# A change to a kernel

A Trainium2 kernel in raw Bass. Each change is traced through the code before it is run; then its result is given, and at the end why.

## The kernel

This version passes the check below. Parts that the changes do not touch are left out, as marked.

~~~python
from collections import namedtuple
from contextlib import ExitStack
import concourse.bass as bass
from concourse import mybir
F32 = mybir.dt.float32
BF16 = mybir.dt.bfloat16
I32 = mybir.dt.int32
ACT = mybir.ActivationFunctionType
ALU = mybir.AluOpType
AX = mybir.AxisListType
P = 128
EPS = 1e-5
_ATTN = ("x", "M_init", "eta_w", "eta_b", "alpha_w", "alpha_b", "gate_w", "gate_b", "vg_w1", "vg_w2")
_FFN = ("Wq", "bq", "Wk", "bk", "Wv", "bv", "Wo", "bo", "router_w", "router_b", "W1", "b1", "W2", "b2",
        "ln1_g", "ln1_b", "ln2_g", "ln2_b")
Inputs = namedtuple("Inputs", _ATTN + _FFN)
def column(ap):
# ... lines 18 to 24 stand in the diff
    NCH = S // CH
    HALVES = P // CH
    TPB = S // P
    CW = CH + 1
# ... lines 29 to 34 stand in the diff
            return ctx.enter_context(nc.sbuf_tensor(name, shape, dt))
        def sem(name):
            return ctx.enter_context(nc.semaphore(name))
        xhat = sb("xhat", [P, B, NCH, CW])
        key = sb("key", [P, B, NCH])
        mt = sb("mt", [P, B, D])
        coef_keep = sb("coef_keep", [P, NCH, B])
        coef_err = sb("coef_err", [P, NCH, B])
        w1t = sb("w1t", [P, D])
        w2t = sb("w2t", [P, D])
        minit_t = sb("minit_t", [P, D])
        with ExitStack() as c2:
            def sb2(name, shape, dt=F32):
# ... lines 48 to 78 stand in the diff
            stat_done = sem2("stat_done")
            mean_done = sem2("mean_done")
# ... lines 81 to 113 stand in the diff
                    act.dma_start(raw_w[:, n, :], w).then_inc(w_in, 16)
# ... lines 115 to 140 stand in the diff
            @block.gpsimd
            def _(pool):
                pool.memset(ident[:], 0.0).then_inc(consts, 1)
# ... lines 144 to 268 stand in the diff
                return c3.enter_context(nc.sbuf_tensor(name, shape, dt))
            def sems(name):
                return [c3.enter_context(nc.semaphore(f"{name}{g}")) for g in range(G)]
            y = sb3("y", [P, G, GB, CH])
            hid = sb3("hid", [P, G, GB * CH])
# ... lines 274 to 287 left out
            ps_y = [c3.enter_context(nc.psum_tensor(f"ps_y{g}", [P, 2, 512], F32)) for g in range(G)]
            ps_h = [c3.enter_context(nc.psum_tensor(f"ps_h{g}", [P, 512], F32)) for g in range(G)]
            ps_v = [c3.enter_context(nc.psum_tensor(f"ps_v{g}", [P, 512], F32)) for g in range(G)]
            start_done = c3.enter_context(nc.semaphore("start_done"))
# ... lines 292 to 299 left out
            HB = GB // 2
# ... lines 301 to 307 left out
            def at(c):
                return slice(c, c + 1) if c.__class__ is int else bass.ds(c, 1)
            @block.tensor
            def _(pe):
                pe.wait_ge(start_done, 2)
                def body(c, first, last):
                    for g in range(G):
                        if not first:
                            pe.wait_ge(mt_done[g], c * GB)
                        for b in range(GB):
                            mm = pe.matmul(ps_y[g][:, b // HB, (b % HB) * CW:(b % HB + 1) * CW], mt[:, g * GB + b, :],
# ... lines 319 to 336 left out
                    def spread(g):
                        pe.wait_ge(diag_done[g], c + 1)
                        for k in range(2):
                            mm = pe.matmul(ps_y[g][:, k, :], ones[:],
                                           diag[:, g, k * HB:(k + 1) * HB, :].rearrange("p b d -> p (b d)"),
                                           start=True, stop=True)
                            mm.then_inc(spread_mm[g], 1)
# ... lines 344 to 351 left out
                def body(c, first, last):
                    if not first:
                        for g in range(G):
                            for b in range(GB):
                                act.wait_ge(mt_done[g], c * GB + (b + 1 - GB))
                                if b >= 2:
                                    act.wait_ge(ssq_done[g], c * GB + (b - 1 - GB))
                                act.activation(sq[:, g, b % 2, :], mt[:, g * GB + b, :], ACT.Square,
                                               accum_out=ssq[:, g, b:b + 1]).then_inc(ssq_done[g], 1)
                    for g in range(G):
                        act.wait_ge(h_mm[g], c + 1)
                        if not first:
                            act.wait_ge(v_mm[g], c)
                        act.activation(hid[:, g], ps_h[g][:], ACT.Silu).then_inc(h_done[g], 1)
# ... lines 366 to 369 left out
                def body(c, first, last):
                    if not first:
                        for g in range(G):
                            pool.wait_ge(norm_c[g], c)
                            pool.tensor_tensor(norm[:, g], norm2[:, g], half[:], ALU.pow).then_inc(norm_done[g], 1)
                    for g in range(G):
                        if last:
                            continue
                        if not first:
                            pool.wait_ge(scale_done[g], c)
                            pool.tensor_tensor(keep[:, g:g + 1], coef_keep[:, at(c), g * GB:(g + 1) * GB], scale[:, g:g + 1],
                                               ALU.mult).then_inc(keep_done[g], 1)
                            pool.wait_ge(keep_done[g], c)
                            factor = keep[:, g]
                        else:
                            pool.wait_ge(start_done, 2)
                            factor = coef_keep[:, 0, g * GB:(g + 1) * GB]
                        pool.tensor_tensor(mta[:, g * GB:(g + 1) * GB, :], mt[:, g * GB:(g + 1) * GB, :],
                                           factor.rearrange("p (b a) -> p b a", a=1).broadcast_to([P, GB, D]),
                                           ALU.mult).then_inc(mta_done[g], 1)
# ... lines 390 to 392 left out
            def _(dve):
# ... lines 394 to 396 left out
                def body(c, first, last):
# ... lines 398 to 401 left out
                    for g in range(G):
# ... lines 403 to 413 left out
                        if first:
                            dve.tensor_copy(out_y, y_part(g, 0, CH)).then_inc(y_done[g], 1)
                            dve.tensor_copy(out_lead, y_part(g, CH, CW)).then_inc(lead_done[g], 1)
                        else:
# ... lines 418 to 421 left out
                            dve.tensor_tensor(out_lead, y_part(g, CH, CW), s, ALU.mult).then_inc(lead_done[g], 1)
                    def error(g):
                        dve.wait_ge(hs_mm[g], c + 1)
                        dve.wait_ge(lead_done[g], c + 1)
                        dve.scalar_tensor_tensor(out=err[:, g], in0=ps_h[g][:, 0:GB], scalar=1.0 / CH, in1=lead[:, g],
                                                 op0=ALU.mult, op1=ALU.add).then_inc(err_done[g], 1)
                        dve.wait_ge(err_done[g], c + 1)
                        dve.tensor_tensor(err_s[:, g:g + 1], err[:, g:g + 1], coef_err[:, at(c), g * GB:(g + 1) * GB],
                                          ALU.mult).then_inc(errs_done[g], 1)
                        dve.wait_ge(errs_done[g], c + 1)
                        dve.tensor_tensor(diag[:, g], ident[:].rearrange("p (a d) -> p a d", a=1).broadcast_to([P, GB, D]),
                                          err_s[:, g].rearrange("p (b a) -> p b a", a=1).broadcast_to([P, GB, D]),
                                          ALU.mult).then_inc(diag_done[g], 1)
# ... lines 435 to 440 left out
                    def update(g):
# ... lines 442 to 444 left out
                        for b in range(GB):
                            if b % HB == 0:
                                dve.wait_ge(spread_mm[g], c * 2 + (b // HB + 1))
                            dve.scalar_tensor_tensor(
                                out=mt[:, g * GB + b, :], in0=ps_y[g][:, b // HB, (b % HB) * D:(b % HB + 1) * D],
                                scalar=key[:, g * GB + b, at(c)], in1=mta[:, g * GB + b, :],
                                op0=ALU.mult, op1=ALU.add).then_inc(mt_done[g], 1)
                    if not last:
                        for g in range(G):
                            dve.wait_ge(h_done[g], c + 1)
                            dve.tensor_reduce(hsum[:, g], hid[:, g].rearrange("p (b t) -> p b t", t=CH), AX.X, ALU.add)\
                               .then_inc(hsum_done[g], 1)
                        error(0)
                        error(1)
                    outputs(0)
                    if not last:
                        update(0)
# ... lines 462 to 474 stand in the diff
    PROWS = 2 * HROWS
    SHIFTS = 3
    KROWS = PROWS + 2 * SHIFTS
    Q_PARTS = (0, 0, 1, 0, 1, 2)
# ... lines 479 to 481 left out
    VW = 32
    RING = 4
    E = io.W1.shape[0]
# ... lines 485 to 498 left out
        if i.__class__ is int and not valid(i, [d for n, _, d in MISC if n == name][0]):
# ... lines 500 to 503 left out
    def wait(engine, semaphore, value):
        if value.__class__ is not int or value > 0:
            engine.wait_ge(semaphore, value)
            if engine.engine == mybir.EngineType.SP:
                engine.sem_inc(sp_passed, 1)
# ... lines 509 to 516 left out
    def on(i, d):
        return i.__class__ is not int or valid(i, d)
    sp_passed, pool_passed, _ = passed_by
    with ExitStack() as ctx:
        def sb(name, shape, dt=F32):
# ... lines 522 to 531 stand in the diff
        vareps = sb("vareps", [P, T])
        rstd = sb("rstd", [P, T])
        neghalf = sb("neghalf", [P, T])
        z = sb("z", [P, T, D])
        z_t = sb("z_t", [P, S])
        qk = sb("qk", [P, 2, S])
        parts = sb("parts", [P, 3, 2, S], BF16)
        qs = [sb(f"qs{r}", [P, PAIRS, S], BF16) for r in range(2)]
        ks = [sb(f"ks{r}", [P, H, S], BF16) for r in range(2)]
# ... lines 541 to 565 left out
        pos_i = sb("pos_i", [P, T], I32)
        stacks = nc.dram_tensor("stacks", (2, 2, H, TERMS, HD, S), BF16, kind="Internal").ap()
        maxima = nc.dram_tensor("maxima", (2, 2, SHIFTS, PAIRS // 2 * T, P), BF16, kind="Internal").ap()
        ps_s = ctx.enter_context(nc.psum_tensor("ps_s", [P, 2, 2, S], F32))
# ... lines 570 to 576 stand in the diff
        misc_free = sem("misc_free")
        vg_copied = sem("vg_copied")
        stat_done = sem("stat_done")
        vareps_done = sem("vareps_done")
        mean_done = sem("mean_done")
        rstd_done = sem("rstd_done")
# ... lines 583 to 612 left out
        route_step = sem("route_step")
        hot_done = sem("hot_done")
        place_step = sem("place_step")
        pos_done = sem("pos_done")
# ... lines 617 to 623 stand in the diff
        SPILLS = 2 * TERMS * 16
        def tokens(b):
            return slice(b * T, b * T + T) if b.__class__ is int else bass.ds(b * T, T)
        def tile_of(b, t):
            return slice(b * T + t, b * T + t + 1) if b.__class__ is int else bass.ds(b * T + t, 1)
        def seq(b):
            return slice(b, b + 1) if b.__class__ is int else bass.ds(b, 1)
        def by_tile(ap):
            return ap.rearrange("p (t d) -> p t d", d=D)
        def bcast_rows(ap):
# ... lines 634 to 647 stand in the diff
                    own = ks[r][:].rearrange("p (pr hh) t -> p pr hh t", hh=2)
                    sp.dma_start(own[PROWS + SHIFTS * hh:PROWS + SHIFTS * (hh + 1), :, hh, :],
                                 minus[:].rearrange("p (a t) -> p a t", a=1).broadcast_to([SHIFTS, PAIRS, S]))\
                      .then_inc(kconst, 16)
            def spill(b, r):
                for side, order in enumerate((Q_PARTS, K_PARTS)):
# ... lines 654 to 672 left out
            def body(i, r):
                if on(i, 0):
                    wait(sp, msplit_step, 3 * (2 * i + 2))
                    spill_maxima(1)
                if on(i, 1):
                    wait(sp, spilled, SPILLS * (i + 2))
                    wait(sp, qk_mm, i * SLOTS)
                    stack(1 - r, 1, st1_in)
                if on(i, 0):
                    shift(i, r, 1, sh1_in)
                if on(i, 2):
                    wait(sp, split_step, 2 * (i + 3))
                    spill(i + 2, r)
                if on(i, 1):
                    wait(sp, msplit_step, 3 * (2 * i + 3))
                    spill_maxima(0)
                    shift(i + 1, 1 - r, 0, sh0_in)
                if on(i, 2):
                    wait(sp, qk_mm, i * SLOTS + SLOTS // 2)
                    wait(sp, spilled, SPILLS * (i + 3))
                    stack(r, 0, st0_in)
# ... lines 694 to 697 left out
        def _(pe):
# ... lines 699 to 701 left out
            def misc(i, r, name):
                wait(pe, misc_free, uses_before(i, name))
                tiles = [slice(t * P, (t + 1) * P) for t in range(T)]
                if name == "vg":
                    wait(pe, vg_copied, i + 3)
                    for t in tiles:
                        mm = pe.transpose(ps_m[:, t], vg_now[:, t], ident[:])
                elif name == "z":
                    wait(pe, z_done, T * (i + 3))
                    for n, t in enumerate(tiles):
                        mm = pe.transpose(ps_m[:, t], z[:, n, :], ident[:])
                elif name in "qkv":
                    if name == "v":
                        for t in tiles:
                            mm = pe.matmul(ps_m[:, t], z_t[:, t], wv[:], start=True, stop=True)
                    else:
                        mm = pe.matmul(ps_m[:], (wq if name == "q" else wk)[:], z_t[:], start=True, stop=True)
                elif name[:2] == "mx":
                    half = int(name[2])
                    wait(pe, max_done, UNITS * (i + 1) if half else UNITS * (i + 1) + UNITS // 2)
                    mm = pe.transpose(ps_m[0:H // 2 * T, 0:P], mx[:, half, :], ident[:])
                elif name[0] == "o":
                    g = int(name[1])
                    wait(pe, o_done, QUADS * (i - 1) + g + 1 if g == 3 else QUADS * i + g + 1)
                    for t in tiles:
                        mm = pe.transpose(ps_m[:, t], o_t[:, g % 2, t], ident[:])
                elif name == "at":
                    for n, t in enumerate(tiles):
                        mm = pe.transpose(ps_m[:, t], attn[:, n].rearrange("p h d -> p (h d)"), ident[:])
                elif name == "wo":
                    for t in tiles:
                        mm = pe.matmul(ps_m[:, t], a_t[:, t], wo[:], start=True, stop=True)
                elif name == "rk":
                    wait(pe, hot_done, i)
                    ahead = hot[:].rearrange("p t e -> p (t e)")
                    for k in range(T + 1):
                        mm = pe.matmul(ps_m[:, 0:(T + 1) * E], (ones if k else lower)[:],
# ... lines 739 to 1050 left out
def experts_program(nc, io, ident, rows_dram, seg, row_w, block_w, count, passed_by, out):
    B, S, D = io.x.shape
    E, _, F = io.W1.shape
    N = B * S
    NB = N // block_w + E - 1
    T = block_w // P
    FT = F // P
    RING = 3
# ... lines 1059 to 1061 left out
    with ExitStack() as ctx:
        def sb(name, shape, dt=F32):
            return ctx.enter_context(nc.sbuf_tensor("e_" + name, shape, dt))
        def sem(name):
            return ctx.enter_context(nc.semaphore("e_" + name))
# ... lines 1067 to 1077 left out
        first = sb("first", [P, NB])
        table = sb("table", [P, 2, NB], I32)
        work = sb("work", [P, 3, NB])
        neghalf = sb("neghalf", [P, T])
# ... lines 1082 to 1086 left out
        biases = [sb(f"biases{r}", [P, 1, FT + 1]) for r in range(RING)]
# ... lines 1088 to 1093 left out
        vareps = sb("vareps", [P, T])
        rstd = sb("rstd", [P, T])
# ... lines 1096 to 1098 left out
        ps_a = ctx.enter_context(nc.psum_tensor("ps_a", [P, block_w], F32))
        ps_f = ctx.enter_context(nc.psum_tensor("ps_f", [P, FT, block_w], F32))
        ps_y = ctx.enter_context(nc.psum_tensor("ps_y", [P, block_w], F32))
        ps_b = ctx.enter_context(nc.psum_tensor("ps_b", [P, block_w], F32))
        consts = sem("consts")
        params_in = sem("params_in")
# ... lines 1105 to 1118 left out
        mean_done = sem("mean_done")
        vareps_done = sem("vareps_done")
        rstd_done = sem("rstd_done")
# ... lines 1122 to 1150 left out
            def body(j, r, before):
                pool.wait_ge(vareps_done, j + 1)
                pool.tensor_tensor(rstd[:], vareps[:], neghalf[:], ALU.pow).then_inc(rstd_done, 1)
                pool.wait_ge(result_done, j + 1)
                pool.wait_ge(ids_done, j + 1)
                pool.sem_inc(pool_passed, 1)
                for t in range(T):
                    pool.indirect_dma_start(out.rearrange("b s d -> (b s) d"),
                                            bass.IndirectOffsetOnAxis(ap=ids[r][:, t:t + 1], axis=0),
                                            result[r][:, t, :], None, bounds_check=N - 1, oob_is_err=False).then_inc(sent[r], 16)
# ... lines 1161 to 1182 left out
            def body(j, r, before):
                at = slice(j, j + 1) if j.__class__ is int else bass.ds(j, 1)
                wait(sp, result_done, j + (1 - RING))
                sp.sem_inc(sp_passed, 1)
                wait(sp, y_done, j + (1 - RING))
                sp.sem_inc(sp_passed, 1)
                start = sp.value_load(table[0:1, 1, at], min_val=0, max_val=E * seg + (E - 2) * block_w)
                sp.dma_start(rows[r][:], rows_dram[bass.ds(start, block_w), :].rearrange("(t p) w -> p t w", p=P))\
                  .then_inc(rows_in[r], 16)
                e = sp.value_load(table[0:1, 0, at], min_val=0, max_val=E - 1)
                one = bass.ds(e, 1)
                sp.dma_start(w1[r][:], io.W1[one].rearrange("a p f -> p (a f)")).then_inc(weights_in[r], 16)
                sp.dma_start(w2[r][:], io.W2[one].rearrange("a (f p) d -> p (a f) d", p=P)).then_inc(weights_in[r], 16)
                sp.dma_start(biases[r][:], biases_all[:, one, :]).then_inc(weights_in[r], 16)
# ... lines 1197 to 1199 left out
            def turn(j, r, arrived):
                pe.wait_ge(rows_in[r], 16 * arrived)
                wait(pe, xt_done, j)
                for t in range(T):
                    mm = pe.transpose(ps_a[:, t * P:(t + 1) * P], rows[r][:, t, 0:D], ident[:])
                mm.then_inc(xt_mm, 1)
# ... lines 1206 to 1225 left out
            def body(j, r, before):
                layer1(j, r, before + 1)
                if j.__class__ is not int or j > 0:
                    back(j - 1, (r - 1) % RING)
                layer2(j, r, before)
# ... lines 1231 to 1249 left out
            def body(j, r, before):
                act.wait_ge(weights_in[r], 48 * (before + 1))
                middle(j, r)
                if j.__class__ is not int or j < NB - 1:
                    inputs(j + 1, (r + 1) % RING)
                end(j, r)
# ... lines 1256 to 1258 left out
        def _(dve):
# ... lines 1260 to 1285 left out
            dve.wait_ge(params_in, 32 * (E + 1))
            def passed():
                dve.sem_inc(dve_passed, 1)
            def body(j, r, before):
# ... lines 1290 to 1301 left out
                for t in range(T):
                    dve.bn_aggr(mv[:, t, :], stats[:, t, :]).then_inc(mean_done, 1)
                dve.wait_ge(mean_done, T * (j + 1))
                dve.tensor_scalar(vareps[:], mv[:, :, 1], EPS, None, ALU.add).then_inc(vareps_done, 1)
                dve.wait_ge(rstd_done, j + 1)
                wait(dve, result_done, j)
                for t in range(T):
                    dve.tensor_scalar(tn[:, t, :], r_in[:, t, :], mv[:, t, 0:1], rstd[:, t:t + 1],
                                      ALU.subtract, ALU.mult).then_inc(tn_done, 1)
                dve.wait_ge(tn_done, T * (j + 1))
                dve.tensor_tensor(tn[:], tn[:], bcast(ln_gb[:, 0, :]), ALU.mult).then_inc(affine, 1)
                dve.wait_ge(affine, 2 * j + 1)
                dve.tensor_tensor(tn[:], tn[:], bcast(ln_gb[:, 1, :]), ALU.add).then_inc(affine, 1)
                dve.wait_ge(affine, 2 * j + 2)
                dve.tensor_tensor(result[r][:], tn[:], rows[r][:, :, D:2 * D], ALU.add).then_inc(result_done, 1)
            blocks(nc.vector, body)
def program(nc, io, out):
    B, S, D = io.x.shape
    E = io.W1.shape[0]
    TILES = B * S // P
    BLOCK_W = 512
    ROW_W = 2 * D + 4
    SEG = B * S + BLOCK_W
    with ExitStack() as ctx:
        ident = ctx.enter_context(nc.sbuf_tensor("ident", [P, P], F32))
        ones = ctx.enter_context(nc.sbuf_tensor("ones", [P, P], F32))
        count = ctx.enter_context(nc.sbuf_tensor("count", [P, E], F32))
        passed_by = [ctx.enter_context(nc.semaphore(f"{engine}_passed")) for engine in ("sp", "pool", "dve")]
        rows_dram = nc.dram_tensor("rows", (E * SEG + (E - 1) * BLOCK_W, ROW_W), F32, kind="Internal").ap()
# ... lines 1331 to 1338 stand in the diff
    import concourse.bacc as bacc
    from concourse.bass_utils import run_bass_kernel_spmd
    nc = bacc.Bacc("TRN2", target_bir_lowering=False, num_devices=1)
    arrays, aps = {}, []
    for name in ["L0_attn_" + n for n in _ATTN] + ["L0_ffn_" + n for n in _FFN]:
        a = np.ascontiguousarray(inputs[name])
        arrays[f"in_{name}"] = a
        aps.append(nc.dram_tensor(f"in_{name}", a.shape, mybir.dt.from_np(a.dtype), kind="ExternalInput").ap())
# ... lines 1347 to 1349 left out
~~~

## The check

Each version is built for the chip and then run in the instruction-level simulator with its race detector on. The run must end, and the outputs must be finite and agree with the reference within bounds. A version can fail by a data race, a semaphore race, a deadlock, NaN or inf, wrong values, a read of memory that it has not written, or a refusal by the build. The simulator fills memory that was never written with NaN and refuses most reads of bytes that still belong to an earlier tile.

## Change 1, to the kernel above

~~~diff
--- before.py
+++ after.py
@@ -18,7 +18,7 @@
     return ap.rearrange("(p a) -> p a", a=1)
 def on_all(ap, n):
     return ap.rearrange("(a n) -> a n", a=1).broadcast_to([P, n])
-def memory_program(nc, io, x_tok, vg_t, ident, ones):
+def memory_program(nc, io, x_tok, vg_t, ident, ones, later_loads):
     B, S, D = io.x.shape
     TILES = B * S // P
     CH = 64
@@ -29,6 +29,8 @@
     G = 2
     GB = B // G
     QUARTERS = 4
+    STRIP = 32
+    STRIPS = P // STRIP
     TQ = TILES // QUARTERS
     with ExitStack() as ctx:
         def sb(name, shape, dt=F32):
@@ -48,31 +50,34 @@
                 return c2.enter_context(nc.sbuf_tensor(name, shape, dt))
             def sem2(name):
                 return c2.enter_context(nc.semaphore(name))
-            xn = sb2("xn", [P, 2, TPB, D])
+            xn = sb2("xn", [P, TILES, D])
             stats = sb2("stats", [P, TILES, 6])
             meanvar = sb2("meanvar", [P, TILES, 2])
             vareps = sb2("vareps", [P, TILES])
             rstd = sb2("rstd", [P, TILES])
             neghalf = sb2("neghalf", [P, TILES])
-            sumsq = sb2("sumsq", [P, TILES])
-            sqdump = sb2("sqdump", [P, 2, D])
+            sumsq = sb2("sumsq", [P, 3, TILES])
             kinv = sb2("kinv", [P, TILES])
             halfmask = sb2("halfmask", [P, HALVES])
             key_w = sb2("key_w", [P, TILES, 2, HALVES])
             vecs = sb2("vecs", [P, 3])
-            wrep = sb2("wrep", [P, 3, P])
+            gate_rep = sb2("gate_rep", [P, P])
+            token_rep = sb2("token_rep", [P, 2, STRIP])
+            strips = sb2("strips", [P, STRIPS])
+            select = sb2("select", [P, STRIPS, P])
+            strip_bias = sb2("strip_bias", [P, 1])
+            sig_sum = sb2("sig_sum", [P, B // 2, NCH])
             biases = sb2("biases", [P, 3])
             raw_w = sb2("raw_w", [P, 3, D])
-            sig = sb2("sig", [P, 2, 2, S])
-            sig_sum = sb2("sig_sum", [P, 2, 2, NCH])
+            sig = sb2("sig", [P, B // 2, S])
             gate = sb2("gate", [P, B, NCH])
             alpha = sb2("alpha", [P, B, NCH])
             eta = sb2("eta", [P, B, NCH])
-            xnk = sb2("xnk", [P, TILES, D])
             ps_t = c2.enter_context(nc.psum_tensor("ps_t", [P, 2, S], F32))
-            ps_g = c2.enter_context(nc.psum_tensor("ps_g", [P, 2, 2, S], F32))
-            ps_k = c2.enter_context(nc.psum_tensor("ps_k", [P, 512], F32))
+            ps_g = c2.enter_context(nc.psum_tensor("ps_g", [P, 2, S], F32))
+            ps_k = c2.enter_context(nc.psum_tensor("ps_k", [P, TILES, 2, HALVES], F32))
             ps_w = c2.enter_context(nc.psum_tensor("ps_w", [P, 4, P], F32))
+            ps_b = c2.enter_context(nc.psum_tensor("ps_means", [P, STRIPS, B // 2, NCH], F32))
             x_in = [sem2(f"x_in{q}") for q in range(QUARTERS)]
             w_in = sem2("w_in")
             consts = sem2("consts")
@@ -81,33 +86,34 @@
             vareps_done = sem2("vareps_done")
             rstd_done = sem2("rstd_done")
             xn_done = sem2("xn_done")
-            sumsq_done = sem2("sumsq_done")
-            kclamp_done = sem2("kclamp_done")
+            sumsq_step = sem2("sumsq_step")
             kinv_done = sem2("kinv_done")
             key_w_done = sem2("key_w_done")
             t_done = sem2("t_done")
             xhat_done = sem2("xhat_done")
             wt_done = sem2("wt_done")
             wt_copied = sem2("wt_copied")
-            wrep_done = sem2("wrep_done")
+            rep_done = sem2("rep_done")
             gates_mm = sem2("gates_mm")
+            bias_done = sem2("bias_done")
+            sum_done = sem2("sum_done")
             sig_done = sem2("sig_done")
-            sigsum_done = sem2("sigsum_done")
+            means_mm = sem2("means_mm")
             key_mm = sem2("key_mm")
             key_done = sem2("key_done")
             gate_mm = sem2("gate_mm")
             gate_done = sem2("gate_done")
             coef_step = sem2("coef_step")
             block = c2.enter_context(nc.Block())
-            def turns(engine, body, n):
-                body(0, True)
-                with engine.Fori(1, n) as i:
-                    body(i, False)
             x_rows = io.x.rearrange("b s d -> (b s) d").rearrange("(i p) d -> p i d", p=P)
+            REPS = 3 + STRIPS
+            def quarter(q):
+                return slice(q * TQ, (q + 1) * TQ)
             @block.sync
             def _(sp):
                 for q in range(QUARTERS):
-                    sp.dma_start(x_tok[:, q * TQ:(q + 1) * TQ, :], x_rows[:, q * TQ:(q + 1) * TQ, :]).then_inc(x_in[q], 16)
+                    sp.dma_start(x_tok[:, quarter(q), :], x_rows[:, quarter(q), :]).then_inc(x_in[q], 16)
+                later_loads(sp)
             @block.scalar
             def _(act):
                 for n, w in enumerate((io.M_init, io.vg_w1, io.vg_w2)):
@@ -115,26 +121,30 @@
                 for n, (w, b) in enumerate(((io.eta_w, io.eta_b), (io.alpha_w, io.alpha_b), (io.gate_w, io.gate_b))):
                     act.dma_start(vecs[:, n:n + 1], column(w)).then_inc(w_in, 16)
                     act.dma_start(biases[:, n:n + 1], on_all(b, 1)).then_inc(w_in, 16)
-                def squares(b, first):
-                    act.wait_ge(xn_done, b + 1)
-                    for j in range(TPB):
-                        if j == 0 and not first:
-                            act.wait_ge(sumsq_done, TPB * b)
-                        if j >= 2:
-                            act.wait_ge(sumsq_done, TPB * b + j - 1)
-                        act.activation(sqdump[:, j % 2, :], xnk[:, bass.ds(b * TPB + j, 1), :], ACT.Square,
-                                       accum_out=sumsq[:, bass.ds(b * TPB + j, 1)]).then_inc(sumsq_done, 1)
-                turns(nc.scalar, squares, B)
                 act.wait_ge(w_in, 16 * 9)
-                def sigmoids(h, first):
+                for k in range(STRIPS):
+                    strip = slice(k * STRIP, (k + 1) * STRIP)
+                    act.activation(strip_bias[strip, :], biases[strip, k % 2:k % 2 + 1], ACT.Copy).then_inc(bias_done, 1)
+                def spread(b, r):
+                    act.wait_ge(t_done, b + 1)
+                    at = slice(b, b + 1) if b.__class__ is int else bass.ds(b, 1)
+                    act.activation(xhat[:, at, :, 0:CH], ps_t[:, r, :].rearrange("p (a c t) -> p a c t", a=1, t=CH),
+                                   ACT.Copy).then_inc(xhat_done, 1)
+                for r in range(2):
+                    spread(r, r)
+                act.wait_ge(bias_done, STRIPS)
+                with nc.scalar.Fori(0, B // 4 - 1) as h:
                     for r in range(2):
-                        act.wait_ge(gates_mm, (h * 2 + r) * 2 + 2)
-                        if r == 0 and not first:
-                            act.wait_ge(sigsum_done, h * 4)
-                        for n in range(2):
-                            act.activation(sig[:, r, n, :], ps_g[:, r, n, :], ACT.Sigmoid,
-                                           bias=biases[:, n:n + 1]).then_inc(sig_done, 1)
-                turns(nc.scalar, sigmoids, B // 2)
+                        for rr in range(2):
+                            spread(h * 4 + (2 * r + rr + 2), rr)
+                        act.wait_ge(gates_mm, h * 2 + (r + 1))
+                        act.activation(sig[:, bass.ds(h * 2 + r, 1), :], ps_g[:, r:r + 1, :], ACT.Sigmoid,
+                                       bias=strip_bias[:]).then_inc(sig_done, 1)
+                for rr in range(2):
+                    spread(B - 2 + rr, rr)
+                for m in (B // 2 - 2, B // 2 - 1):
+                    act.wait_ge(gates_mm, m + 1)
+                    act.activation(sig[:, m, :], ps_g[:, m % 2, :], ACT.Sigmoid, bias=strip_bias[:]).then_inc(sig_done, 1)
                 act.wait_ge(gate_mm, 1)
                 act.activation(gate[:].rearrange("p b c -> p (b c)"), ps_w[:, 3, :], ACT.Sigmoid,
                                bias=biases[:, 2:3]).then_inc(gate_done, 1)
@@ -144,125 +154,142 @@
                 pool.memset(ones[:], 1.0).then_inc(consts, 1)
                 pool.memset(neghalf[:], -0.5).then_inc(consts, 1)
                 pool.memset(halfmask[:], 1.0 / CH).then_inc(consts, 1)
-                pool.wait_ge(consts, 4)
+                pool.memset(strips[:], 1.0 / (CH * STRIP)).then_inc(consts, 1)
+                pool.wait_ge(consts, 5)
                 pool.affine_select(out=ident[:], in_=ident[:], compare_op=ALU.not_equal, fill=1.0, base=0,
                                    pattern=[[-1, P]], channel_multiplier=1).then_inc(consts, 1)
                 pool.affine_select(out=halfmask[:, 0:1], in_=halfmask[:, 0:1], compare_op=ALU.is_ge, fill=0.0,
                                    base=CH - 1, pattern=[[0, 1]], channel_multiplier=-1).then_inc(consts, 1)
                 pool.affine_select(out=halfmask[:, 1:2], in_=halfmask[:, 1:2], compare_op=ALU.is_ge, fill=0.0,
                                    base=-CH, pattern=[[0, 1]], channel_multiplier=1).then_inc(consts, 1)
-                pool.wait_ge(vareps_done, 1)
-                pool.tensor_tensor(rstd[:], vareps[:], neghalf[:], ALU.pow).then_inc(rstd_done, 1)
-                pool.wait_ge(kclamp_done, 1)
-                pool.tensor_tensor(kinv[:], sumsq[:], neghalf[:], ALU.pow).then_inc(kinv_done, 1)
+                pool.affine_select(out=strips[:], in_=strips[:], compare_op=ALU.is_ge, fill=0.0, base=0,
+                                   pattern=[[-STRIP, STRIPS]], channel_multiplier=1).then_inc(consts, 1)
+                pool.wait_ge(consts, 9)
+                pool.affine_select(out=strips[:], in_=strips[:], compare_op=ALU.is_ge, fill=0.0, base=STRIP - 1,
+                                   pattern=[[STRIP, STRIPS]], channel_multiplier=-1).then_inc(consts, 1)
+                for q in range(QUARTERS):
+                    at = quarter(q)
+                    pool.wait_ge(vareps_done, q + 1)
+                    pool.tensor_tensor(rstd[:, at], vareps[:, at], neghalf[:, at], ALU.pow).then_inc(rstd_done, 1)
+                    pool.wait_ge(rstd_done, q + 1)
+                    pool.tensor_tensor(sumsq[:, 0, at], meanvar[:, at, 1], rstd[:, at], ALU.mult).then_inc(sumsq_step, 1)
+                    pool.wait_ge(sumsq_step, 3 * q + 1)
+                    pool.tensor_tensor(sumsq[:, 1, at], sumsq[:, 0, at], rstd[:, at], ALU.mult).then_inc(sumsq_step, 1)
+                    pool.wait_ge(sumsq_step, 3 * q + 2)
+                    pool.tensor_scalar(sumsq[:, 2, at], sumsq[:, 1, at], float(D), 1e-10, ALU.mult, ALU.max)\
+                        .then_inc(sumsq_step, 1)
+                    pool.wait_ge(sumsq_step, 3 * q + 3)
+                    pool.tensor_tensor(kinv[:, at], sumsq[:, 2, at], neghalf[:, at], ALU.pow).then_inc(kinv_done, 1)
+                    halves = halfmask[:].rearrange("p (a h) -> p a h", a=1).broadcast_to([P, TQ, HALVES])
+                    pool.wait_ge(kinv_done, q + 1)
+                    pool.tensor_tensor(key_w[:, at, 0, :], kinv[:, at].rearrange("p (i a) -> p i a", a=1)
+                                       .broadcast_to([P, TQ, HALVES]), halves, ALU.mult).then_inc(key_w_done, 1)
+                    pool.wait_ge(key_w_done, 2 * q + 1)
+                    pool.tensor_tensor(key_w[:, at, 1, :], halves, key_w[:, at, 0, :], ALU.subtract).then_inc(key_w_done, 1)
             @block.tensor
             def _(pe):
-                pe.wait_ge(consts, 7)
-                pe.wait_ge(w_in, 16 * 9)
-                for n in range(3):
-                    mm = pe.transpose(ps_w[:, n, :], raw_w[:, n, :], ident[:])
-                mm.then_inc(wt_done, 1)
-                pe.wait_ge(wrep_done, 3)
-                def gates(b, r):
-                    pe.wait_ge(xhat_done, b + 1)
-                    for n in range(2):
-                        pe.matmul(ps_g[:, r, n, :], wrep[:, n, :], xhat[:, bass.ds(b, 1), :, 0:CH],
-                                  start=True, stop=True).then_inc(gates_mm, 1)
-                def turn(r):
+                def mean_keys(b):
+                    pe.wait_ge(key_w_done, 2 * (b * TPB // TQ) + 2)
+                    for i in range(b * TPB, (b + 1) * TPB):
+                        mm = pe.matmul(ps_k[:, i].rearrange("p k h -> p (k h)"), xn[:, i, :],
+                                       key_w[:, i].rearrange("p k h -> p (k h)"), start=True, stop=True)
+                    if b == B - 1:
+                        mm.then_inc(key_mm, 1)
+                def gates(m):
+                    pe.wait_ge(xhat_done, 2 * m + 2)
+                    if m == 0:
+                        pe.wait_ge(rep_done, REPS)
+                    if m >= 2:
+                        pe.wait_ge(sig_done, m - 1)
+                    for k in range(STRIPS):
+                        mm = pe.matmul(ps_g[k * STRIP:(k + 1) * STRIP, m % 2, :], token_rep[:, k % 2, :],
+                                       xhat[:, 2 * m + k // 2, :, 0:CH], start=True, stop=True)
+                    mm.then_inc(gates_mm, 1)
+                pe.wait_ge(consts, 10)
+                for b in range(B):
+                    pe.wait_ge(xn_done, b + 1)
+                    if b >= 2:
+                        pe.wait_ge(xhat_done, b - 1)
                     for j in range(TPB):
-                        mm = pe.transpose(ps_t[:, r, j * P:(j + 1) * P], xn[:, r, j, :], ident[:])
+                        mm = pe.transpose(ps_t[:, b % 2, j * P:(j + 1) * P], xn[:, b * TPB + j, :], ident[:])
                     mm.then_inc(t_done, 1)
-                def pair_turned(h, first):
-                    for r in range(2):
-                        pe.wait_ge(xn_done, h * 2 + r + 1)
-                        if r == 0 and not first:
-                            pe.wait_ge(xhat_done, h * 2)
-                        turn(r)
-                def pair_gates(h, first):
-                    for r in range(2):
-                        if r == 0 and not first:
-                            pe.wait_ge(sig_done, h * 4)
-                        gates(h * 2 + r, r)
-                turns(nc.tensor, pair_turned, B // 2)
-                turns(nc.tensor, pair_gates, B // 2)
-                pe.wait_ge(key_w_done, 2)
-                for i in range(TILES):
-                    mm = pe.matmul(ps_k[:, i * 2 * HALVES:(i + 1) * 2 * HALVES], xnk[:, i, :],
-                                   key_w[:, i].rearrange("p k h -> p (k h)"), start=True, stop=True)
-                mm.then_inc(key_mm, 1)
-                pe.wait_ge(key_done, 1)
-                pe.matmul(ps_w[:, 3, :], wrep[:, 2, :], key[:].rearrange("p b c -> p (b c)"), start=True, stop=True).then_inc(gate_mm, 1)
+                    if b == 0:
+                        pe.wait_ge(w_in, 16 * 9)
+                        for n in range(3):
+                            mm = pe.transpose(ps_w[:, n, :], raw_w[:, n, :], ident[:])
+                        mm.then_inc(wt_done, 1)
+                    else:
+                        mean_keys(b - 1)
+                        if b % 2 == 0:
+                            gates(b // 2 - 1)
+                mean_keys(B - 1)
+                gates(B // 2 - 1)
+                pe.wait_ge(key_done, 2)
+                pe.matmul(ps_w[:, 3, :], gate_rep[:], key[:].rearrange("p b c -> p (b c)"), start=True, stop=True)\
+                  .then_inc(gate_mm, 1)
+                pe.wait_ge(sum_done, 2)
+                for k in range(STRIPS):
+                    mm = pe.matmul(ps_b[:, k].rearrange("p m c -> p (m c)"), select[:, k, :],
+                                   sig_sum[:].rearrange("p m c -> p (m c)"), start=True, stop=True)
+                mm.then_inc(means_mm, 1)
             @block.vector
             def _(dve):
-                for q in range(QUARTERS):
+                def statistics(q):
                     dve.wait_ge(x_in[q], 16)
                     for i in range(q * TQ, (q + 1) * TQ):
                         dve.bn_stats(stats[:, i, :], x_tok[:, i, :]).then_inc(stat_done, 1)
                     for i in range(q * TQ, (q + 1) * TQ):
                         dve.wait_ge(stat_done, i + 1)
                         dve.bn_aggr(meanvar[:, i, :], stats[:, i, :]).then_inc(mean_done, 1)
-                dve.wait_ge(mean_done, TILES)
-                dve.tensor_scalar(vareps[:], meanvar[:, :, 1], EPS, None, ALU.add).then_inc(vareps_done, 1)
-                dve.wait_ge(wt_done, 1)
-                for n, w in enumerate((minit_t, w1t, w2t)):
-                    dve.tensor_copy(w[:], ps_w[:, n, :]).then_inc(wt_copied, 1)
-                for n in range(3):
-                    dve.tensor_scalar(wrep[:, n, :], ones[:], vecs[:, n:n + 1], None, ALU.mult).then_inc(wrep_done, 1)
-                dve.wait_ge(rstd_done, 1)
-                def normalise(b, r):
-                    for j in range(TPB):
-                        i = b * TPB + j
-                        cp = dve.tensor_scalar(xnk[:, bass.ds(i, 1), :], x_tok[:, bass.ds(i, 1), :],
-                                               meanvar[:, bass.ds(i, 1), 0], rstd[:, bass.ds(i, 1)],
-                                               ALU.subtract, ALU.mult)
-                        last = dve.tensor_scalar(xn[:, r, j, :], x_tok[:, bass.ds(i, 1), :],
-                                                 meanvar[:, bass.ds(i, 1), 0], rstd[:, bass.ds(i, 1)],
-                                                 ALU.subtract, ALU.mult)
-                    last.then_inc(xn_done, 1)
-                def spread(b, r):
-                    dve.tensor_copy(xhat[:, bass.ds(b, 1), :, 0:CH],
-                                    ps_t[:, r, :].rearrange("p (a c t) -> p a c t", a=1, t=CH)).then_inc(xhat_done, 1)
-                def gate_sums(b, r):
-                    dve.wait_ge(sig_done, 2 * b + 2)
-                    for n in range(2):
-                        dve.tensor_reduce(sig_sum[:, r, n, :], sig[:, r, n, :].rearrange("p (c t) -> p c t", t=CH),
-                                          AX.X, ALU.add).then_inc(sigsum_done, 1)
-                    dve.wait_ge(sigsum_done, 2 * b + 2)
-                    dve.tensor_scalar(eta[:, bass.ds(b, 1), :], sig_sum[:, r, 0:1, :], 0.2 / CH, None, ALU.mult)\
-                       .then_inc(coef_step, 1)
-                    dve.tensor_scalar(alpha[:, bass.ds(b, 1), :], sig_sum[:, r, 1:2, :], 0.5 / CH, 0.5, ALU.mult,
-                                      ALU.add).then_inc(coef_step, 1)
-                def pair_normalised(h, first):
-                    if not first:
-                        dve.wait_ge(t_done, h * 2)
-                    for r in range(2):
-                        normalise(h * 2 + r, r)
-                    for r in range(2):
-                        dve.wait_ge(t_done, h * 2 + r + 1)
-                        spread(h * 2 + r, r)
-                turns(nc.vector, pair_normalised, B // 2)
-                dve.wait_ge(sumsq_done, TILES)
-                dve.tensor_scalar(sumsq[:], sumsq[:], 1e-10, None, ALU.max).then_inc(kclamp_done, 1)
-                with nc.vector.Fori(0, B // 2) as h:
-                    for r in range(2):
-                        gate_sums(h * 2 + r, r)
-                dve.wait_ge(kinv_done, 1)
-                halves = halfmask[:].rearrange("p (a h) -> p a h", a=1).broadcast_to([P, TILES, HALVES])
-                dve.tensor_tensor(key_w[:, :, 0, :], kinv[:].rearrange("p (i a) -> p i a", a=1)
-                                  .broadcast_to([P, TILES, HALVES]), halves, ALU.mult).then_inc(key_w_done, 1)
-                dve.wait_ge(key_w_done, 1)
-                dve.tensor_tensor(key_w[:, :, 1, :], halves, key_w[:, :, 0, :], ALU.subtract).then_inc(key_w_done, 1)
+                    dve.wait_ge(mean_done, (q + 1) * TQ)
+                    dve.tensor_scalar(vareps[:, quarter(q)], meanvar[:, quarter(q), 1], EPS, None, ALU.add)\
+                       .then_inc(vareps_done, 1)
+                def normalise(q):
+                    dve.wait_ge(rstd_done, q + 1)
+                    for i in range(q * TQ, (q + 1) * TQ):
+                        ins = dve.tensor_scalar(xn[:, i, :], x_tok[:, i, :], meanvar[:, i, 0:1], rstd[:, i:i + 1],
+                                                ALU.subtract, ALU.mult)
+                        if i % TPB == TPB - 1:
+                            ins.then_inc(xn_done, 1)
+                statistics(0)
+                for q in range(QUARTERS):
+                    if q < QUARTERS - 1:
+                        statistics(q + 1)
+                    normalise(q)
+                    if q == 0:
+                        dve.wait_ge(wt_done, 1)
+                        for n, w in enumerate((minit_t, w1t, w2t)):
+                            dve.tensor_copy(w[:], ps_w[:, n, :]).then_inc(wt_copied, 1)
+                        dve.tensor_scalar(gate_rep[:], ones[:], vecs[:, 2:3], None, ALU.mult).then_inc(rep_done, 1)
+                        for n in range(2):
+                            dve.tensor_scalar(token_rep[:, n, :], ones[:, 0:STRIP], vecs[:, n:n + 1], None, ALU.mult)\
+                               .then_inc(rep_done, 1)
+                        for k in range(STRIPS):
+                            dve.tensor_scalar(select[:, k, :], ones[:], strips[:, k:k + 1], None, ALU.mult)\
+                               .then_inc(rep_done, 1)
+                for part in range(2):
+                    at = slice(part * B // 4, (part + 1) * B // 4)
+                    dve.wait_ge(sig_done, (part + 1) * B // 4)
+                    dve.tensor_reduce(sig_sum[:, at], sig[:, at].rearrange("p m (c t) -> p m c t", t=CH), AX.X, ALU.add)\
+                       .then_inc(sum_done, 1)
                 dve.wait_ge(key_mm, 1)
-                means = ps_k[:, 0:B * NCH * 2].rearrange("p (b i k h) -> p k b i h", b=B, i=TPB, k=2)
+                means = ps_k[:].rearrange("p (b i) k h -> p k b i h", b=B)
                 dve.tensor_copy(key[:].rearrange("p b (i h) -> p b i h", h=HALVES), means[:, 0]).then_inc(key_done, 1)
                 dve.tensor_copy(xhat[:, :, :, CH].rearrange("p b (i h) -> p b i h", h=HALVES), means[:, 1])\
                    .then_inc(key_done, 1)
+                dve.wait_ge(means_mm, 1)
+                sigmoids = ps_b[:].rearrange("p (j n) m c -> p n m j c", n=2)
+                dve.tensor_scalar(eta[:].rearrange("p (m j) c -> p m j c", j=2), sigmoids[:, 0], 0.2, None, ALU.mult)\
+                   .then_inc(coef_step, 1)
+                dve.tensor_scalar(alpha[:].rearrange("p (m j) c -> p m j c", j=2), sigmoids[:, 1], 0.5, 0.5, ALU.mult,
+                                  ALU.add).then_inc(coef_step, 1)
                 dve.wait_ge(gate_done, 1)
-                dve.wait_ge(coef_step, 2 * B)
+                dve.wait_ge(coef_step, 2)
                 dve.tensor_tensor(coef_err[:].rearrange("p c b -> p b c"), gate[:], eta[:], ALU.mult).then_inc(coef_step, 1)
                 dve.tensor_tensor(alpha[:], gate[:], alpha[:], ALU.mult).then_inc(coef_step, 1)
+                dve.wait_ge(coef_step, 4)
                 dve.tensor_scalar(gate[:], gate[:], -1.0, 1.0, ALU.mult, ALU.add).then_inc(coef_step, 1)
-                dve.wait_ge(coef_step, 2 * B + 3)
+                dve.wait_ge(coef_step, 5)
                 dve.tensor_tensor(coef_keep[:].rearrange("p c b -> p b c"), gate[:], alpha[:], ALU.add).then_inc(coef_step, 1)
         with ExitStack() as c3:
             def sb3(name, shape, dt=F32):
@@ -462,13 +489,14 @@
                         update(1)
                     outputs(1)
                 steps(nc.vector, body)
-def attention_program(nc, io, x_tok, vg_t, ident, ones, rows_dram, SEG, row_w, count, passed_by):
+def attention_program(nc, io, x_tok, vg_t, ident, ones, rows_dram, SEG, row_w, count, passed_by, loaded):
     B, S, D = io.x.shape
     H = 16
     HD = D // H
     SCALE = HD ** -0.5
     T = S // P
     PAIRS = H // 2
+    LOADS = 12
     QUADS = H // 4
     TERMS = 6
     HROWS = TERMS * HD
@@ -522,10 +550,7 @@
             return ctx.enter_context(nc.sbuf_tensor("a_" + name, shape, dt))
         def sem(name):
             return ctx.enter_context(nc.semaphore("a_" + name))
-        wq, wk, wv, wo = (sb(n, [P, D]) for n in ("wq", "wk", "wv", "wo"))
-        bqk = sb("bqk", [P, 2])
-        rows_b = sb("rows_b", [P, 6, D])
-        router_b = sb("router_b", [P, 1])
+        wq, wk, wv, wo, bqk, rows_b, router_b, w_in = loaded
         vg_now = sb("vg_seq", [P, S])
         stats = sb("stats", [P, T, 6])
         mv = sb("mv", [P, T, 2])
@@ -570,7 +595,6 @@
         ps_x = ctx.enter_context(nc.psum_tensor("ps_x", [P, 2, S], F32))
         ps_o = ctx.enter_context(nc.psum_tensor("ps_o", [P, S], F32))
         ps_m = ctx.enter_context(nc.psum_tensor("ps_m", [P, S], F32))
-        w_in = sem("w_in")
         consts = sem("consts")
         kconst = sem("kconst")
         misc_full = sem("misc_full")
@@ -617,7 +641,6 @@
         scattered = sem("scattered")
         block = ctx.enter_context(nc.Block())
         bv, bo, ln_g, ln_b, rw = (rows_b[:, n, :] for n in range(5))
-        LOADS = 12
         CONSTS = 14
         STACKS = 3 * 16
         SHIFTED = 16
@@ -634,14 +657,6 @@
             return ap.rearrange("p (a d) -> p a d", a=1).broadcast_to([P, T, D])
         @block.sync
         def _(sp):
-            for n, w in enumerate((io.Wq, io.Wk, io.Wv, io.Wo)):
-                sp.dma_start((wq, wk, wv, wo)[n][:], w).then_inc(w_in, 16)
-            sp.dma_start(bqk[:, 0:1], column(io.bq)).then_inc(w_in, 16)
-            sp.dma_start(bqk[:, 1:2], column(io.bk)).then_inc(w_in, 16)
-            for n, w in enumerate((io.bv, io.bo, io.ln1_g, io.ln1_b)):
-                sp.dma_start(rows_b[:, n, :], on_all(w, D)).then_inc(w_in, 16)
-            sp.dma_start(rw, io.router_w.rearrange("d a -> a d").broadcast_to([P, D])).then_inc(w_in, 16)
-            sp.dma_start(router_b[:], on_all(io.router_b, 1)).then_inc(w_in, 16)
             sp.wait_ge(consts, CONSTS)
             for r in range(2):
                 for hh in range(2):
@@ -1331,8 +1346,22 @@
         with ExitStack() as tokens:
             x_tok = tokens.enter_context(nc.sbuf_tensor("x_tok", [P, TILES, D], F32))
             vg_t = tokens.enter_context(nc.sbuf_tensor("vg_t", [P, B, S], F32))
-            memory_program(nc, io, x_tok, vg_t, ident, ones)
-            attention_program(nc, io, x_tok, vg_t, ident, ones, rows_dram, SEG, ROW_W, count, passed_by)
+            wq, wk, wv, wo = (tokens.enter_context(nc.sbuf_tensor(n, [P, D], F32)) for n in ("wq", "wk", "wv", "wo"))
+            bqk, rows_b, router_b = (tokens.enter_context(nc.sbuf_tensor(n, shape, F32))
+                                     for n, shape in (("bqk", [P, 2]), ("rows_b", [P, 5, D]), ("router_b", [P, 1])))
+            params_in = tokens.enter_context(nc.semaphore("params_in"))
+            def later_loads(sp):
+                for n, w in enumerate((io.Wq, io.Wk, io.Wv, io.Wo)):
+                    sp.dma_start((wq, wk, wv, wo)[n][:], w).then_inc(params_in, 16)
+                sp.dma_start(bqk[:, 0:1], column(io.bq)).then_inc(params_in, 16)
+                sp.dma_start(bqk[:, 1:2], column(io.bk)).then_inc(params_in, 16)
+                for n, w in enumerate((io.bv, io.bo, io.ln1_g, io.ln1_b)):
+                    sp.dma_start(rows_b[:, n, :], on_all(w, D)).then_inc(params_in, 16)
+                sp.dma_start(rows_b[:, 4, :], io.router_w.rearrange("d a -> a d").broadcast_to([P, D])).then_inc(params_in, 16)
+                sp.dma_start(router_b[:], on_all(io.router_b, 1)).then_inc(params_in, 16)
+            memory_program(nc, io, x_tok, vg_t, ident, ones, later_loads)
+            attention_program(nc, io, x_tok, vg_t, ident, ones, rows_dram, SEG, ROW_W, count, passed_by,
+                              (wq, wk, wv, wo, bqk, rows_b, router_b, params_in))
         experts_program(nc, io, ident, rows_dram, SEG, ROW_W, BLOCK_W, count, passed_by, out)
 def kernel(**inputs):
     import numpy as np
~~~

### Trace

**1. Hunks in order.**
- Signature: `later_loads` added; `STRIP = 32`, `STRIPS = 4`.
- Buffers: `xn` becomes `[P, TILES, D]`, `xnk`/`sqdump`/`wrep` go; `sumsq`, `sig`, `sig_sum` are reshaped; `gate_rep`, `token_rep`, `strips`, `select`, `strip_bias` are new. `ps_g` shrinks, `ps_k` is reshaped, `ps_means` is new.
- Semaphores: `sumsq_step`, `rep_done`, `bias_done`, `sum_done`, `means_mm` are new. `turns` goes.
- SP: calls `later_loads(sp)`.
- ACT: strip biases, `spread`, sigmoids.
- Pool: `strips`, and a quarterly chain to `key_w`.
- PE: one unrolled loop over `b`.
- DVE: quarterly statistics and normalise, replicas, sums, coefficients.
- Attention and `program`: parameters are allocated and loaded earlier, on `params_in`; `rows_b` goes from 6 rows to 5.

**2. Sizes.** `ps_w[:, 3, :]` (128 columns) takes `key` flattened, so B·NCH = 128. The dimension values are not printed; the layouts fit S = 512, D = 128, B = 16, NCH = 8, TPB = 4, TILES = 64, TQ = 16, and the trips below use these.

**3. Pool constants.** Five memsets give `consts` 5; the wait is 5. Four selects give 9; `pool.wait_ge(consts, 9)` can pass only with all nine, since the tenth is not yet issued. The last select gives 10, and PE waits for 10. The first `strips` select keeps p − 32k ≥ 0, the second 31 + 32k − p ≥ 0: column k holds 1/(64·32) on partitions 32k..32k+31. Sound.

**4. Pool quarters.** Does Pool read anything early? `vareps_done` q+1 comes from an instruction placed after `dve.wait_ge(mean_done, (q + 1) * TQ)`, so `meanvar` of the quarter is complete. `sumsq_step` rises by three a quarter: waits 1, 2, 3 for q=0 and 10, 11, 12 for q=3. Each intermediate has its own plane of `sumsq`. The value is D·var·rstd², the sum of squares of a normalised row, clamped at 1e-10 as before. `key_w_done` waits are 1, 3, 5, 7, and end at 8. All operands are SBUF. It closes by value and order.

**5. DVE statistics and replicas.** The order is statistics 0, 1, normalise 0, replicas, statistics 2, normalise 1, and so on. `normalise(q)` waits `rstd_done` q+1. `xn_done` rises at each i % 4 == 3, so it reaches 16. Replicas read `ones`, `strips`, `vecs`, with no direct wait on their writers. `dve.wait_ge(wt_done, 1)` closes that: PE issued those transposes after `consts` 10 and `w_in` 144, and nine DMAs make 144. `rep_done` is 1 + 2 + 4 = 7 = `REPS`.

**6. PE and ACT first trips: can they block each other?** PE b=0 and b=1 transpose into slots 0 and 1 without ACT. `mean_keys(0)` waits `key_w_done` 2, from Pool quarter 0, which needs only DVE statistics. ACT spreads 0 and 1: `xhat_done` 2. PE b=2 waits 1, transposes, does `mean_keys(1)`, then `gates(0)` with `xhat_done` 2 and `rep_done` 7: `gates_mm` 1. DVE reaches the replicas after four batches and `wt_done`, so it does not wait on that gate.
ACT h=0, r=0 spreads 2, then 3. Spread 3 needs `t_done` 4, PE at b=3, which waits `xhat_done` 2. Then sigmoid 0 with `gates_mm` 1. No cycle.

**7. Middle and last trips.** `gates(2)` at b=6 waits `xhat_done` 6 and `sig_done` 1. ACT issues sigmoid 0 before spreads 4 and 5, so both arrive. At h=2, r=1 ACT spreads 8+2+0+2 = 12 and 13, then sigmoid 5 with `gates_mm` 6, from PE at b=12. After the loop it spreads 14 and 15. `gates(6)` at b=14 needs `xhat_done` 14 and `sig_done` 5: met. `gates(7)` needs 16 and 6: met. The tail waits `gates_mm` 7 and 8. No deadlock. `mean_keys(4)` waits 2·(16//16)+2 = 4, matching quarter 1.

**8. Slot reuse.** `ps_t[:, b % 2]` is overwritten at b after `xhat_done` b−1, which means spread b−2 finished. ACT's slot rr equals the parity of b in every trip. `ps_g[:, m % 2]` is overwritten after `sig_done` m−1, meaning sigmoid m−2 finished. Each slot is one 2 KiB bank, so the other slot's reader is in another bank.

**9. Four gate matmuls in one bank.** Does `start=True` four times damage an earlier strip? Outputs are partitions 32k, one quadrant each. The Trainium skill's PSUM page limits the clear to the bank's written quadrants, and these groups do not accumulate further. The TensorE page allows column tiles at starts 0/32/64/96. The stationary operand has 32 columns. Legal, and all 128 partitions are written before the sigmoid.

**10. Values of the strips.** Strip k uses `token_rep[:, k % 2]` and batch 2m + k//2, with bias `k % 2` in `strip_bias`, complete at `bias_done` 4. `select[:, k]` sums 32 equal rows over 64·32, giving the chunk mean on every partition. `(j n)` gives j = k//2, n = k%2, and eta's `(m j)` gives batch 2m + j. The factors 0.2, and 0.5 with 0.5, match the old ones once 1/CH is folded in.

**11. Tail.** DVE reduces at `sig_done` 4 and 8, then waits `key_mm`. PE increments that at b = 15 before `gates(7)`, which needs nothing from the DVE tail. Then `key_done` 2, gate matmul, `sum_done` 2, means. `coef_step` goes 2, 4, 5, with `gate` overwritten only after both its readers finish. No cycle and no stale read.

**12. PSUM sharing.** `ps_k` and `ps_means` are 1 KiB each; with bank padding the five tensors use 2+2+1+1+1 = 7 banks. If packed, `ps_k` would share a bank with `ps_w[:, 0:2]`, and `ps_means` with `ps_w[:, 2:4]`. DVE copying `ps_w` beside `mean_keys`, or ACT reading `ps_w[:, 3]` beside the means, could then collide. The raw allocator's placement is not printed and the Trainium skill does not say; this stays a risk, not a finding.

**13. Moved loads.** Twelve DMAs: 4 + 2 + 4 + 1 + 1 = 12 = `LOADS`, on one semaphore, passed as `w_in` in the unpacking order. The tensors live in `tokens`, outside both programs, so memory-phase buffers do not alias them. `rows_b` rows 0 to 4 are all written, and the unpacking uses `range(5)`. Lines waiting on `w_in` are left out, but the total is unchanged.

**14. SBUF.** `xn` grows by about 28 KiB and `xnk` frees 32; `sig` grows by 8 KiB, and parameters plus replicas add about 8. `x_tok`, `vg_t`, `xhat`, `xn` and `sig` come to roughly 145 KiB, with small items far below 208.

**15. Weighing.** No printed line yields a deadlock, an early read or a wrong factor. The riskiest new access is PE rewriting `ps_g[:, m % 2, :]` under ACT's sigmoid, closed by `pe.wait_ge(sig_done, m - 1)`. The remaining doubt is placement of the half-bank PSUM tensors, which would show as a bank conflict. The forecast is a pass.

Verdict before the run: it passes the check (chance of passing: 79 in 100).

### Result

The version passed the check.

## Why change 1 passed

A near version was refused by the build:

~~~text
ValueError: Tensor name 'ps_b' already used (TensorDebugInfo(tensor_name='ps_b', format='NHCW', shape=VecI64([128, 4, 8, 8])))
  line 1377, in kernel: program(nc, Inputs(*aps), out)
  line 1365, in program: experts_program(nc, io, ident, rows_dram, SEG, ROW_W, BLOCK_W, count, passed_by, out)
  line 1117, in experts_program: ps_b = ctx.enter_context(nc.psum_tensor("ps_b", [P, block_w], F32))
~~~

From that version to this one:

~~~diff
--- before.py
+++ after.py
@@ -78,5 +78,5 @@
             ps_k = c2.enter_context(nc.psum_tensor("ps_k", [P, TILES, 2, HALVES], F32))
             ps_w = c2.enter_context(nc.psum_tensor("ps_w", [P, 4, P], F32))
-            ps_b = c2.enter_context(nc.psum_tensor("ps_b", [P, STRIPS, B // 2, NCH], F32))
+            ps_b = c2.enter_context(nc.psum_tensor("ps_means", [P, STRIPS, B // 2, NCH], F32))
             x_in = [sem2(f"x_in{q}") for q in range(QUARTERS)]
             w_in = sem2("w_in")
~~~

The place that could most easily have broken, and that a run shows breaking, is a name. Change 1 adds a fifth PSUM tensor to the `c2` scope of the memory phase. The near version called it "ps_b", and the build stopped: "Tensor name 'ps_b' already used", with shape [128, 4, 8, 8]. The traceback ends in `experts_program` at `nc.psum_tensor("ps_b", [P, block_w], F32)`.

The first tensor was entered on `c2`, inside `memory_program`, which had returned by then. So the message shows that leaving the scope does not release a tensor's name. This version keeps the Python variable `ps_b` but allocates `"ps_means"`, the only line that differs. The new SBUF names "wq" and "bqk" in `program` carry no prefix, while attention and experts prefix theirs with "a_" and "e_".

The handshake holds by code. With B = 16, `gates(m)` rewrites `ps_g[:, m % 2, :]` only after `pe.wait_ge(sig_done, m - 1)`, which covers sigmoid m − 2, the last reader of that slot. `ps_t` is guarded by `pe.wait_ge(xhat_done, b - 1)`. ACT issues sigmoid 0 before spreads 4 and 5, so PE and ACT do not block each other. Dropping either wait is not run.

On a chip. No chip run of this version is shown, and a pass in the simulator leaves that open.

The trace in hindsight. The forecast was right. Steps 6 to 8 decided it: the trips and slot waits recount correctly. Step 6 has one false phrase, "b=0 and b=1 transpose into slots 0 and 1 without ACT": PE waits `w_in` 144 at b=0, before the b=1 transposes, and those nine DMAs are issued by `act.dma_start`. ACT issues them first, so no cycle follows.

No step checked whether a new tensor's name was unique in the program, the risk on which the near version failed; step 13 checked only counts, order, ownership and writers. The message's shape confirms the assumed B = 16 and NCH = 8. Step 12 rested on unprinted PSUM placement, and step 13 on left-out `w_in` waits. Where the tensors lie stays unprinted.

To carry over. When a change adds a raw tensor in one phase of a multi-phase kernel, compare its name string with those of every other phase, since a closed scope does not free the name. Then check that each reused PSUM slot waits for its last reader.
